# A change to a kernel

A Trainium2 kernel in raw Bass. Each change is traced through the code before it is run; then its result is given, and at the end why.

## The inputs

The reference program's inputs, by name, type and shape:

~~~text
x: float32 [4, 1024, 256]
ctx_768: float32 [4, 77, 192]
mask_BxS2_bk0: bool [4, 77]
L0_xattn_ln_x_g: float32 [192]
L0_xattn_ln_x_b: float32 [192]
L0_xattn_ln_l_g: float32 [256]
L0_xattn_ln_l_b: float32 [256]
L0_xattn_qn_g: float32 [64]
L0_xattn_kn_g: float32 [64]
L0_xattn_Wq: float32 [256, 256]
L0_xattn_Wkv: float32 [512, 192]
L0_xattn_Wlkv: float32 [512, 256]
L0_xattn_Wo: float32 [256, 256]
L0_xattn_bo: float32 [256]
L0_ffn_gate_w: float32 [64, 256]
L0_ffn_gate_bias: float32 [64]
L0_ffn_w_gate: float32 [64, 256, 128]
L0_ffn_w_up: float32 [64, 256, 128]
L0_ffn_w_down: float32 [64, 128, 256]
~~~

## The kernel

This version passes the check below. Parts that the changes do not touch are left out, as marked.

~~~python
from contextlib import ExitStack
import numpy as np
import concourse.bass as bass
from concourse import mybir
F32 = mybir.dt.float32
F32R = mybir.dt.float32r
BF16 = mybir.dt.bfloat16
U32 = mybir.dt.uint32
I32 = mybir.dt.int32
U8 = mybir.dt.uint8
ALU = mybir.AluOpType
ACT = mybir.ActivationFunctionType
AX = mybir.AxisListType
P = 128
B, S, D = 4, 1024, 256
NCTX, DCTX = 77, 192
H, DH = 4, 64
PR = H // 2
TPB = S // P
QT = 4
QW = QT * P
NKT = TPB + 1
NCP = NCTX + 1
NK = S + NCP
VW = DH + 1
VP = 3 * DH
NSC = 3
E, TOPK, G, TG, CAP = 64, 8, 8, 4, 256
EG = E // G
I = 128
ROUTE_SCALE = 2.5
NTOK = B * S
DUMP = CAP
ROW = D + 1 + E
LN_EPS = 1e-5
RMS_EPS = 1e-8
BIG = 1e30
MAGIC = 0x5F3759DF
SIDE = 3
RING = 8
JOIN_PARTS = 8
W_FREE = (16, 22, 39)
W_BUFS = W_FREE[-1]
NPR = 3
KEY_PAIRS = (NKT + 1) // 2
def key_order(b):
    return (0, 1, 2, 3, 4, 5, 6, 7, TPB) if b == 0 else (4, 5, 6, 7, 0, 1, 2, 3, TPB)
COST = {"z": {"act": 0.6}, "ln_turn": {"pe": 0.25, "act": 0.95}, "qk": {"pe": 1.75, "act": 1.2},
        "v": {"pe": 0.9, "act": 0.4, "dve": 0.7}, "rs": {"dve": 0.7}, "norm": {"pool": 1.8}, "norm_q": {"pool": 1.5},
        "hi": {"act": 1.7}, "lo": {"pool": 1.3}, "ql": {"pool": 1.8}, "q_turn": {"pe": 0.45, "act": 0.6},
        "k_turn": {"pe": 0.45, "act": 0.6}, "kv_done": {}, "stats": {"dve": 0.9}, "x_next": {},
        "max": {"pe": 0.45, "dve": 1.4}, "max_ctx": {"pe": 0.6, "dve": 0.5}, "neg": {"dve": 0.4},
        "qb": {"pe": 0.9, "act": 1.2}, "residual": {"pool": 3.2}, "proj": {"pe": 0.9, "dve": 1.1}, "store": {},
        "hn_scale": {"dve": 0.7}, "hn": {"act": 0.6}, "hn_turn": {"pe": 0.25, "act": 0.4},
        "logits": {"pe": 0.45, "act": 0.25}, "gates": {"dve": 0.9}, "group_sums": {"dve": 2.2}, "groups": {"dve": 0.9},
        "group_ids": {"dve": 0.9}, "mask_groups": {"dve": 1.2}, "bar_groups": {"dve": 0.9}, "best": {"dve": 0.9},
        "replace": {"dve": 1.2}, "chosen": {"dve": 0.8}, "count": {"dve": 0.8}, "pos": {"pe": 0.6, "dve": 0.9},
        "slots": {"dve": 1.5}, "slot_ids": {"dve": 0.4}, "weights": {"dve": 1.2}, "scale_weights": {"dve": 1.0},
        "scat": {"pool": 1.2}, "scale": {"dve": 1.3}, "lag": {}}
SCORES, VALUES, COPIES = {"pe": 0.95, "act": 1.2}, {"pe": 1.75}, {"act": 2.4}
SLOT = 2.4
STATS_PIECES = 9
CHOICE = ("gates", "group_sums", "groups", "group_ids", "mask_groups", "bar_groups", "best", "replace", "chosen",
          "count", "pos", "slots", "slot_ids", "weights", "scale_weights")
FILLS = 4
HALF_SCATTERS = 16 * QT * TOPK
PHASE = 2 * NKT * PR
KEY_PACE = 4
ROOM = 1
START = -60
HALVES = ((0, QT // 2), (QT // 2, QT))
LAST = (B - 1, 1, PR - 1)
def passes_of(blk):
    return HALVES if blk == LAST else ((0, QT),)
class Plan:
    def __init__(self):
        self.tasks, self.units, self.steps, self.blocks, self.passes = [], [], [], [], []
        self.slots, self.load, self.at, self.newest, self.routed = {}, {}, {}, {}, []
        order = [(b, x, pr) for b in range(B) for x in range(2) for pr in range(PR)]
        n_slots = PHASE * 2 * B
        last = n_slots - 2 * NKT
        for g in range(n_slots):
            if g < last:
                self.fill(g, SCORES if g % 2 == 0 else VALUES)
            else:
                self.fill(g, {e: (SCORES.get(e, 0.0) + VALUES.get(e, 0.0)) / 2 for e in ("pe", "act")})
            if g % (2 * NKT) == 2 * NKT - 1:
                self.fill(g, COPIES)
        steps = [(*blk, kt, *part) for blk in order for part in passes_of(blk) for kt in range(NKT)]
        value_slot = [2 * n + 1 if 2 * n + 1 < last else last + n - last // 2 for n in range(len(steps))]
        self.keys(0, START, START, 3)
        self.maxima((0, 0, 0), START, -3)
        for n, blk in enumerate(order[:-1]):
            self.scales(blk, 2 * NKT * (n + 1), 0, QT)
        for n, part in enumerate(HALVES):
            self.scales(LAST, last + NKT * (n + 1), *part)
        self.put(("residual", 0, 0), 0)
        for b in range(B):
            a = 2 * PHASE * b
            for n, blk in enumerate([(b, 0, 1), (b, 1, 0), (b, 1, 1)]):
                self.maxima(blk, a + 2 * NKT * n, a + 2 * NKT * (n + 1) - 4)
            if b + 1 < B:
                self.stats(b + 1, a - 10 if b else a)
                self.keys(b + 1, a, a + PHASE, KEY_PACE)
                self.maxima((b + 1, 0, 0), a + PHASE + 2 * NKT, a + 2 * PHASE - 4)
            for x in range(2):
                if (b, x) != (0, 0):
                    self.route((b, 0) if x else (b - 1, 1), a + PHASE * x + 4)
        for n, part in enumerate(HALVES):
            self.route((B - 1, 1), last + NKT * (n + 1), *part)
        for g in range(START, 0):
            for t in self.slots.get(g, ()):
                self.add(*t)
        self.add("scores", *steps[0])
        n = 0
        for g in range(n_slots):
            if (g % 2 == 0 or g >= last) and n + 1 < len(steps):
                self.add("scores", *steps[n + 1])
            done = value_slot[n] == g
            if done:
                self.add("values", *steps[n])
                n += 1
            for t in self.slots.get(g, ()):
                self.add(*t)
            if done and steps[n - 1][3] == NKT - 1:
                self.add("o_copy", *steps[n - 1][:3], *steps[n - 1][4:])
        for g in sorted(self.slots):
            if g >= n_slots:
                for t in self.slots[g]:
                    self.add(*t)
    def fill(self, g, cost):
        for e, c in cost.items():
            at = g
            while c > 0:
                have = self.load.get((e, at), 0.0)
                part = min(c, max(SLOT - have, 0.0))
                self.load[(e, at)] = have + part
                c -= part
                at += 1
    def put(self, t, first, after=(), room=ROOM):
        first = max([first, self.newest.get(t[0], first)] + [self.at[k] + hop for k, hop in after])
        cost = COST[t[0]]
        def over(g):
            return max([0.0] + [self.load.get((e, g), 0.0) + c - SLOT for e, c in cost.items()])
        g = min(range(first, first + room + 1), key=over)
        self.slots.setdefault(g, []).append(t)
        for e, c in cost.items():
            self.load[(e, g)] = self.load.get((e, g), 0.0) + c
        self.at[t] = self.newest[t[0]] = g
        return g
    def chain(self, tasks, first, after=(), pace=0):
        for n, t in enumerate(tasks):
            self.put(t, first + int(pace * n), after)
            after = [(t, 0 if n + 1 < len(tasks) and set(COST[tasks[n + 1][0]]) == set(COST[t[0]]) else 1)]
        return after
    def scales(self, blk, first, q0, q1):
        self.chain([("scale", *blk, q) for q in range(q0, q1)], first + 1, pace=1)
    def stats(self, b, first):
        self.put(("x_next", b), first, [(("z", b - 1, TPB), 1)])
        self.chain([("stats", b, n) for n in range(STATS_PIECES)], first, [(("x_next", b), 4)])
    def keys(self, b, first, free, pace):
        begin = max(first, self.at[("stats", b, STATS_PIECES - 1)] + 1 if b else first)
        for pair in range(KEY_PAIRS):
            tiles = key_order(b)[2 * pair:2 * pair + 2]
            for j in tiles:
                n = key_order(b).index(j)
                self.put(("z", b, j), begin + int(pace * n), [(("v", b, key_order(b)[n - 2]), 1)] if n >= 2 else [])
                self.put(("ln_turn", b, j), first, [(("z", b, j), 1)])
                read = [(("lo", b, pair - 2), 1), (("ql", b, pair - 2), 1)] if pair >= 2 else []
                self.put(("qk", b, j), first, [(("ln_turn", b, j), 1)] + read)
                self.put(("v", b, j), first, [(("qk", b, j), 1)])
            after = self.chain([("rs", b, pair, n) for n in range(4)], first, [(("v", b, tiles[-1]), 1)])
            after = self.chain([("norm", b, pair)] + ([("norm_q", b, pair)] if pair < KEY_PAIRS - 1 else []), first, after)
            turned = [(("k_turn", b, key_order(b)[2 * pair - 1]), 1), (("ql", b, pair - 1), 1)] if pair else []
            self.put(("hi", b, pair), first, after + turned)
            self.put(("lo", b, pair), first, [(("hi", b, pair), 1)])
            if pair < KEY_PAIRS - 1:
                late = free if tiles[0] < QT else first
                self.put(("ql", b, pair), late, [(("lo", b, pair), 0)])
                for j in tiles:
                    self.put(("q_turn", b, j), late, [(("hi", b, pair), 1)])
            for j in tiles:
                self.put(("k_turn", b, j), first, [(("lo", b, pair), 1)])
        self.put(("kv_done", b), first, [(("k_turn", b, TPB), 1), (("ql", b, KEY_PAIRS - 2), 0)])
    def maxima(self, blk, first, due):
        b, x, pr = blk
        halves = (0, 1) if b == 0 else (1, 0)
        tasks = [("max", b, x, pr, t, half) for half in halves for t in range(QT)]
        tasks += [("max_ctx", b, x, 2 * pr), ("max_ctx", b, x, 2 * pr + 1)]
        if first > 0:
            first = max(first, self.at[("kv_done", b)] + 1)
        pace = max(due - 3 - first, 0) / len(tasks)
        after = [(("neg", *self.last_blk), 1)] if first > 0 else []
        for n, t in enumerate(tasks):
            made = [(("k_turn", b, QT * t[5] + QT - 1 if t[0] == "max" else TPB), 1), (("q_turn", b, QT * x + QT - 1), 1)]
            self.put(t, first + int(pace * n), after + made, 1)
        self.put(("neg", *blk), first, [(tasks[-1], 1), (tasks[-3], 1)], 0)
        self.put(("qb", *blk), first, [(("neg", *blk), 1), (("ql", b, KEY_PAIRS - 2), 1)], 0)
        self.last_blk = blk
    def route(self, half, first, t0=0, t1=QT):
        b, x = half
        parts = [(t, t + 1) for t in range(t0, t1)] if t0 else [(t0, t1)]
        after = self.chain(self.route_tasks(b, x, t0, t1), first, [(("scale", b, x, PR - 1, t1 - 1), 1)])
        for part in parts:
            tasks = [(kind, b, x, *part) for kind in CHOICE]
            self.routed = self.chain(tasks, first, after + self.routed)
            for q in range(*part):
                for k in range(TOPK):
                    n = (q - part[0]) * TOPK + k
                    wait = n // 2 if (b, x) >= (B - 2, 1) else n
                    self.put(("scat", b, x, q, k), self.at[tasks[-1]] + 1 + wait, self.routed, 2)
    def add(self, kind, *args):
        if kind in ("ln_turn", "qk", "v", "q_turn", "k_turn", "max_ctx", "proj", "hn_turn", "logits", "pos"):
            self.units.append((kind, *args))
        if kind in ("max", "qb"):
            self.units += [(kind, *args, i) for i in range(2)]
        if kind == "scores":
            self.steps.append(args)
            if args[3] == 0:
                self.passes.append(args[:3] + args[4:])
                if args[4] == 0:
                    self.blocks.append(args[:3])
        self.tasks.append((kind, *args))
    def route_tasks(self, b, x, t0, t1):
        tiles = range(t0, t1)
        out = [("proj", b, x, t) for t in tiles]
        if t1 == QT:
            out.append(("store", b, x))
        out += [("hn_scale", b, x, n, t0, t1) for n in range(4)]
        out += [("hn", b, x, t) for t in tiles]
        if (b, x) != (B - 1, 1):
            out.append(("residual", b, 1) if x == 0 else ("residual", b + 1, 0))
        for t in tiles:
            out.append(("hn_turn", b, x, t))
            if t > t0:
                out.append(("logits", b, x, t - 1))
        return out + [("logits", b, x, t1 - 1)]
def build(nc, a, out):
    with ExitStack() as ctx:
        def sem(name):
            return ctx.enter_context(nc.semaphore(name))
        slot_rows = nc.dram_tensor("slot_rows", [E * CAP, ROW], F32).ap()
        odd_sum = nc.dram_tensor("odd_sum", [NTOK + DUMP, D], F32).ap()
        names = ["x_loaded", "ctx_loaded", "wqkv_in", "wkvx_in", "qk_g_in", "misc_in", "mask_loaded", "mask_made",
                 "const_made", "empty_made", "pads_made", "filled", "vec_step", "pool_step", "stats_done", "z_made", "unit_full",
                 "emptied_act", "emptied_vec", "squares_summed", "rs_made", "normed", "hi_made", "lo_made", "ql_made",
                 "kb_copied0", "kb_copied1", "neg_made", "scores_full", "probs_made", "values_done",
                 "o_copied", "o_scaled", "xres_loaded", "xres_based", "x2_stored", "hn_scaled", "hn_made", "sel_made",
                 "slots_made", "rows_made", "scattered0", "scattered1",
                 *[f"w_early{n}" for n in range(3)], *[f"w_loaded{n}" for n in range(W_BUFS)],
# ... lines 251 to 253 left out
def rsqrt(v, link, x, shifted, y, t, pieces=range(4)):
    if 0 in pieces:
        link(v.tensor_scalar(shifted, x.bitcast(U32), 1, None, ALU.logical_shift_right))
        link(v.tensor_scalar(y.bitcast(I32), shifted, -1.0, float(MAGIC), ALU.mult, ALU.add))
    for n in pieces:
        if n > 0:
            link(v.scalar_tensor_tensor(t, y, -0.5, y, ALU.mult, ALU.mult))
            link(v.tensor_tensor(t, t, x, ALU.mult))
            link(v.scalar_tensor_tensor(y, t, 1.5, y, ALU.add, ALU.mult))
def layernorm_stats(v, link, s, m, b, piece):
    eps_v, scale, scale2, half, shifted = (m[n] for n in ("st_v", "ln_s", "st_r", "st_t", "st_i"))
    mean, var = m["mv"][:, :, 0], m["mv"][:, :, 1]
    lat = slice(0, TPB)
# ... lines 267 to 275 left out
    elif piece == 3:
        for j in range(NKT):
            rj = P if j < TPB else NCTX
            i = v.bn_aggr(m["mv"][0:rj, j, :], m["bn"][0:rj, j, :])
        link(i)
    elif piece == 4:
        link(v.tensor_scalar(eps_v[:], var, LN_EPS, None, ALU.add))
        rsqrt(v, link, eps_v[:], shifted[:], scale[:], half[:], (0, 1))
    elif piece == 5:
        rsqrt(v, link, eps_v[:], shifted[:], scale[:], half[:], (2, 3))
    elif piece == 6:
        link(v.tensor_tensor(eps_v[:, lat], scale[:, lat], scale[:, lat], ALU.mult))
        link(v.tensor_tensor(eps_v[:, lat], eps_v[:, lat], var[:, lat], ALU.mult))
        link(v.tensor_scalar(eps_v[:, lat], eps_v[:, lat], LN_EPS, None, ALU.add))
        rsqrt(v, link, eps_v[:, lat], shifted[:, lat], scale2[:, lat], half[:, lat], (0,))
    elif piece == 7:
        rsqrt(v, link, eps_v[:, lat], shifted[:, lat], scale2[:, lat], half[:, lat], (1, 2))
    else:
        rsqrt(v, link, eps_v[:, lat], shifted[:, lat], scale2[:, lat], half[:, lat], (3,))
        link(v.tensor_tensor(scale[:, lat], scale[:, lat], scale2[:, lat], ALU.mult))
        v.scalar_tensor_tensor(m["ln_nb"][:], mean, -1.0, scale[:], ALU.mult, ALU.mult).then_inc(s["stats_done"], 1)
def program(nc, a, out, slot_rows, odd_sum, s, ctx):
    def sb(name, shape, dt=F32):
        return ctx.enter_context(nc.sbuf_tensor(name, shape, dt))
    with ExitStack() as first:
        def sb_first(name, shape, dt=F32):
            return first.enter_context(nc.sbuf_tensor(name, shape, dt))
        pool_mem = sb_first("pool", [P, PR * NKT * VP + TPB * D + 4 * 2 * D])
        K = [sb_first("K0", [P, H, NK], F32R), sb_first("K1", [P, H, NK], F32R)]
        Q0, Q1 = sb_first("Q0", [P, H, QW], F32R), [sb_first("Q1a", [P, H, QW], F32R), sb_first("Q1b", [P, H, QW], F32R)]
# ... lines 306 to 337 left out
    token_id = sb("token_id", [P, TPB])
    x_at, raw_at = PR * NKT * VP, PR * NKT * VP + TPB * D
    V = [pool_mem[:, 0:x_at].rearrange("p (g t d) -> p g t d", g=PR, t=NKT), V1[:]]
    den = sb("den", [P, QW])
# ... lines 342 to 346 left out
    mask_row = sb("mask_row", [1, B, NCP], F32R)
    bn = sb("bn", [P, NKT, 6])
    mv = sb("mv", [P, NKT, 2])
    st_v, st_t, st_r = (sb(n, [P, NKT]) for n in ("st_v", "st_t", "st_r"))
    st_i = sb("st_i", [P, NKT], U32)
    ln_s, ln_nb = sb("ln_s", [P, NKT]), sb("ln_nb", [P, NKT])
    z = sb("z", [P, 2, D])
    lnT = sb("lnT", [P, 2, 2, P])
# ... lines 355 to 377 left out
    ps_s = ctx.enter_context(nc.psum_tensor("ps_s", [P, NSC, QW], F32))
    ps_o = ctx.enter_context(nc.psum_tensor("ps_o", [P, 2, QW], F32))
    ps_u = ctx.enter_context(nc.psum_tensor("ps_u", [P, SIDE, 512], F32))
    m = locals()
    def parts(t, count, size):
        return [t[:, size * n:size * (n + 1)] for n in range(count)]
    w_at = parts(pool_2, 8, 3 * D) + parts(K0_2, 5, 3 * D) + parts(Q1a_2, 2, 3 * D) + parts(QL1a_2, 1, 3 * D)
    w_at += parts(Q0_2, 2, 3 * D) + parts(QL0_2, 1, 3 * D) + parts(sq_2, 1, 3 * D) + parts(st_2, 2, 3 * D)
    w_at += parts(K1_2, 5, 3 * D) + parts(Kb_2, 5, 3 * D) + parts(probs_2, 4, 3 * D) + parts(Q1b_2, 2, 3 * D)
    w_at += parts(qbT1_2, 1, 3 * D)
    xr = parts(wqkv_2, 2, 2 * ROW) + parts(wkvx_2, 1, 2 * ROW) + parts(rows0_2, 2, 2 * ROW)
    xr += parts(rows1_2, 2, 2 * ROW) + parts(qbT0_2, 1, 2 * ROW)
    xr = [k.rearrange("p (t r) -> p t r", t=2) for k in xr]
    y_out = [k.rearrange("p (t d) -> p t d", t=2) for k in parts(V1_2, 6, 2 * D) + parts(oT_2, 2, 2 * D)]
    xT = [k.rearrange("p (c q) -> p c q", c=2) for k in parts(QL1b_2, 2, 2 * CAP)]
    silu, hid = parts(xres_2, 4, CAP)[0:2], parts(xres_2, 4, CAP)[2:4]
    row_ids = sb("row_ids", [P, RING, 2], U32)
    ps_x, ps_g, ps_y = (k.rearrange("p b (t q) -> p b t q", t=2) for k in (ps_s[:, 0:2], ps_u[:, 0:2], ps_o[:, 0:2]))
    slots_dram = slot_rows.rearrange("(e p t) r -> e p t r", p=P, t=2)
    plan = Plan()
    units, steps, blocks = plan.units, plan.steps, plan.blocks
    unit_no = {u: i for i, u in enumerate(units)}
    step_no = {u: i for i, u in enumerate(steps)}
    block_no = {u: i for i, u in enumerate(blocks)}
    pass_no = {u: i for i, u in enumerate(plan.passes)}
    logit_units = [u for u in units if u[0] == "logits"]
    turn_units = [u for u in units if u[0] == "hn_turn"]
    pos_units = [u for u in units if u[0] == "pos"]
    part_no = {(*u[1:3], q): n for n, u in enumerate(pos_units) for q in range(u[3], u[4])}
    def owner(u):
        return "vec" if u[0] in ("max", "max_ctx", "proj", "pos") else "act"
    emptied = []
    for i, u in enumerate(units):
        emptied.append(sum(owner(w) == owner(u) for w in units[:i + 1]))
    def bank(u):
        return ps_u[:, unit_no[u] % SIDE, :]
    def wait_full(eng, u):
        eng.wait_ge(s["unit_full"], unit_no[u] + 1)
    def wait_empty(eng, u):
        eng.wait_ge(s["emptied_" + owner(u)], emptied[unit_no[u]])
    def wait_pass(eng, blk, q0, q1):
        eng.wait_ge(s["values_done"], NKT * (pass_no[(*blk, q0, q1)] + 1))
    def wait_block(eng, blk):
        wait_pass(eng, blk, *passes_of(blk)[-1])
    def rows_of(j):
        return P if j < TPB else NCTX
    def queries(b, x):
        return (Q0, QL0) if x == 0 else (Q1[b % 2], QL1[b % 2])
    quarters = st[:].rearrange("p c a (g e) d -> p (c a g) (e d)", e=2).rearrange("p k (f d) -> p k f d", f=4)
    def raw_pairs(at):
        return raw[:, at % 2].rearrange("p c a (g e) d -> p (c a g) e d", e=2)
    def made(b, j, each=NKT, of=1):
        return each * b + key_order(b).index(j) // of
    def of_tiles(pair):
        return slice(0, 4 * PR) if pair < KEY_PAIRS - 1 else slice(2 * PR, 3 * PR)
    def ql_count(at):
        return (KEY_PAIRS - 1) * (at // KEY_PAIRS) + min(at % KEY_PAIRS + 1, KEY_PAIRS - 1)
    def keys_of(pair):
        return slice(2 * PR, of_tiles(pair).stop)
    def norms(r, at, pair):
        flat = r[:, at % 2].rearrange("p c a h -> p (c a h)")
        return flat if pair < KEY_PAIRS - 1 else flat[:, 2 * H:3 * H]
    x_dram = a["x"].rearrange("(b t p) d -> b p t d", b=B, p=P)
    out_dram = out[0:NTOK, :].rearrange("(b t p) d -> b p t d", b=B, p=P)
    empty = rows[0][:, 0:2, :]
    with ExitStack() as inner, nc.Block() as block:
        inner.enter_context(nc.allow_non_contiguous_dma(reason="small constants"))
        @block.sync
        def _(sp):
            def fill_slots(half):
                mine = slice(half * E // 2, (half + 1) * E // 2)
                sp.dma_start(slot_rows.rearrange("(e p t) r -> p e (t r)", p=P, t=2)[:, mine, :],
                             empty.rearrange("p t r -> p (t r)").unsqueeze(1).to_broadcast([P, E // 2, 2 * ROW])
                             ).then_inc(s["filled"], 16)
            def copy_kb(b, pr):
                for h in range(2 * pr, 2 * pr + 2):
                    high = slice(0, DH) if h % 2 == 0 else slice(DH, 2 * DH)
                    sp.dma_start(Kb[0:DH, h, 0:NK].bitcast(F32), K[b % 2][high, h, :].bitcast(F32)
                                 ).then_inc(s[f"kb_copied{pr}"], 16)
# ... lines 457 to 471 left out
            for t in plan.tasks:
                kind = t[0]
                if kind == "kv_done":
                    b = t[1]
                    wait_empty(sp, ("k_turn", b, NKT - 1))
                    if b:
                        wait_block(sp, (b - 1, 1, 0))
                    copy_kb(b, 0)
                    if b == 0:
                        copy_kb(0, 1)
                elif kind == "o_copy" and t[2:4] == (1, 1):
                    b = t[1]
                    if b + 1 < B:
                        wait_block(sp, t[1:4])
                        copy_kb(b + 1, 1)
                    if b == B - 2:
                        sp.wait_ge(s["z_made"], NKT * B)
                        sp.wait_ge(s["lo_made"], KEY_PAIRS * B)
                        sp.wait_ge(s["ql_made"], (KEY_PAIRS - 1) * B)
                        for e in range(W_FREE[0]):
                            sp.dma_start(w_at[e], a["wexp"][e]).then_inc(s["w_early0"], 16)
                elif kind == "o_copy" and t[1:4] == (B - 1, 0, PR - 1):
                    wait_block(sp, t[1:4])
                    sp.wait_ge(s["squares_summed"], NKT * B)
                    for e in range(W_FREE[0], W_FREE[1]):
                        sp.dma_start(w_at[e], a["wexp"][e]).then_inc(s["w_early1"], 16)
                elif kind == "store":
                    b, x = t[1:]
                    wait_empty(sp, ("proj", b, x, QT - 1))
                    sp.dma_start(out_dram[b][:, QT * x:QT * x + QT, :], xres[:]).then_inc(s["x2_stored"], 16)
                elif kind == "residual":
                    b, x = t[1:]
                    before = 2 * b + x
                    if before:
                        sp.wait_ge(s["x2_stored"], 16 * before)
                        sp.wait_ge(s["hn_made"], QT * before)
                    sp.dma_start(xres[:], x_dram[b][:, QT * x:QT * x + QT, :]).then_inc(s["xres_loaded"], 16)
                elif kind == "x_next":
                    b = t[1]
                    sp.wait_ge(s["z_made"], NKT * b)
                    sp.dma_start(xin, x_dram[b]).then_inc(s["x_loaded"], 16)
                    sp.dma_start(xctx[:], a["ctx"][b]).then_inc(s["ctx_loaded"], 16)
                    if b == 1:
# ... lines 515 to 517 left out
                        sp.dma_start(odd_sum.rearrange("(p t) d -> p t d", p=P),
                                     rows[1][:, 0:1, 0:D].to_broadcast([P, (NTOK + DUMP) // P, D])
                                     ).then_inc(s["filled"], 16)
            wait_block(sp, (B - 1, 1, PR - 1))
            for e in range(W_FREE[1], W_FREE[2]):
                sp.dma_start(w_at[e], a["wexp"][e]).then_inc(s["w_early2"], 16)
            def load_rows(e):
                sp.dma_start(xr[e % RING], slots_dram[e]).then_inc(s[f"x_in{e % RING}"], 16)
# ... lines 526 to 537 left out
        def _(pool):
            n_pool = 0
            def link(ins):
                nonlocal n_pool
                n_pool += 1
                ins.then_inc(s["pool_step"], 1)
                pool.wait_ge(s["pool_step"], n_pool)
            link(pool.memset(ident[:], 0.0))
            pool.affine_select(out=ident[:], in_=ident[:], compare_op=ALU.not_equal, fill=1.0, base=0,
                               pattern=[[-1, P]], channel_multiplier=1).then_inc(s["const_made"], 1)
            pool.memset(rows[1][:], 0.0)
# ... lines 549 to 557 left out
            link(pool.memset(ones[:], 1.0))
            pool.affine_select(out=tri[:], in_=ones[:], compare_op=ALU.is_gt, fill=0.0, base=0, pattern=[[1, P]],
                               channel_multiplier=-1)
            pool.iota(slot_base[:], pattern=[[CAP, E]], base=1, channel_multiplier=0,
# ... lines 562 to 566 left out
            def scatter(b, x, q, k):
                n = part_no[(b, x, q)]
                if k == 0:
                    pool.wait_ge(s["slots_made"], n + 1)
                    pool.wait_ge(s["rows_made"], n + 1)
                    pool.wait_ge(s["hn_made"], QT * (2 * b + x) + q + 1)
                    pool.wait_ge(s["filled"], 16 * FILLS)
                pool.indirect_dma_start(
                    out=slot_rows, out_offset=bass.IndirectOffsetOnAxis(ap=slot_idx[x][:, q, k:k + 1], axis=0),
                    in_=rows[x][:, q, :], in_offset=None, bounds_check=E * CAP - 1,
                    oob_is_err=False).then_inc(s[f"scattered{x}"], 16)
            for t in plan.tasks:
# ... lines 579 to 608 left out
                elif kind == "ql":
# ... lines 610 to 614 left out
                    if b > x:
                        wait_full(pool, ("qb", b - 1 - x, x, PR - 1, 1))
                    for i in range(2):
                        mine = slice(PR * i, PR * (i + 1))
# ... lines 619 to 650 left out
        def _(pe):
            def free_bank(u):
                if unit_no[u] >= SIDE:
                    wait_empty(pe, units[unit_no[u] - SIDE])
            pe.wait_ge(s["const_made"], 1)
            for t in plan.tasks:
# ... lines 657 to 699 left out
                elif kind == "max":
                    b, x, pr, tile, half = t[1:]
                    if (x, pr) == (0, 0):
                        wait_empty(pe, ("k_turn", b, QT * half + QT - 1))
                        wait_empty(pe, ("q_turn", b, QT - 1))
                    for i in range(2):
# ... lines 706 to 726 left out
                elif kind == "qb":
                    b, x, pr = t[1:]
                    pe.wait_ge(s["neg_made"], 2 * PR * b + PR * x + pr + 1)
                    pe.wait_ge(s["ql_made"], (KEY_PAIRS - 1) * (b + 1))
                    for hh in range(2):
# ... lines 732 to 755 left out
                elif kind == "values":
# ... lines 757 to 759 left out
                    if kt == 0:
                        if n == 0:
                            pe.wait_ge(s["pads_made"], 4)
                        else:
                            pe.wait_ge(s["o_copied"], pass_no[(b, x, pr, q0, q1)])
                    for hh in range(2):
                        pe.wait_ge(s["probs_made"], 2 * n + hh + 1)
# ... lines 767 to 769 left out
                elif kind == "proj":
                    b, x, tile = t[1:]
                    pe.wait_ge(s["o_scaled"], QT * block_no[(b, x, PR - 1)] + tile + 1)
                    if (b, x, tile) == (0, 0, 0):
                        pe.wait_ge(s["misc_in"], 16 * 4)
# ... lines 775 to 784 left out
                elif kind == "logits":
                    n = logit_units.index(t)
                    wait_empty(pe, ("hn_turn",) + t[1:])
                    for c in range(2):
                        i = pe.matmul(bank(t)[:, 0:E], hnT[:, n % 2, c, :], gate[:, c, :],
                                      start=(c == 0), stop=(c == 1))
                    i.then_inc(s["unit_full"], 1)
                elif kind == "pos":
                    n = pos_units.index(t)
                    if n == 0:
                        pe.wait_ge(s["const_made"], 2)
                    pe.wait_ge(s["sel_made"], n + 1)
                    first, end = t[3:]
                    for tile in range(first, end):
# ... lines 799 to 804 left out
            def turn(e):
                pe.wait_ge(s[f"x_in{e % RING}"], 16 * (e // RING + 1))
                if e >= 2:
                    pe.wait_ge(s["turned_copied"], e - 1)
                for k in range(2):
                    for t in range(2):
                        i = pe.transpose(ps_x[:, e % 2, k, t * P:(t + 1) * P], xr[e % RING][:, t, k * P:(k + 1) * P],
                                         ident[:])
                i.then_inc(s["rows_turned"], 1)
# ... lines 814 to 828 left out
            def down(e):
                pe.wait_ge(s["h_made"], e + 1)
                if e >= 2:
                    pe.wait_ge(s["y_made"], e - 1)
                for t in range(2):
                    i = pe.matmul(ps_y[:, e % 2, t, :], hid[e % 2][:, t * P:(t + 1) * P],
                                  w_at[e % W_BUFS][:, 4 * I:4 * I + D], start=True, stop=True)
                i.then_inc(s["y_full"], 1)
# ... lines 837 to 846 left out
        def _(act):
            for t in plan.tasks:
# ... lines 849 to 890 left out
                elif kind == "v":
                    b, j = t[1:]
                    rj = rows_of(j)
                    if j == key_order(b)[0] and b >= 2:
                        wait_block(act, (b - 2, 1, PR - 1))
                    v_pairs = V[b % 2].rearrange("p g t (k d) -> p g t k d", d=DH)
                    act.activation(v_pairs[0:rj, :, j, 0:3:2, :], bank(t)[0:rj, 0:D].rearrange(
                        "p (g k d) -> p g k d", g=PR, k=2), ACT.Copy).then_inc(s["emptied_act"], 1)
                elif kind == "hi":
                    b, pair = t[1:]
# ... lines 901 to 905 left out
                    if pair < KEY_PAIRS - 1:
                        act.activation(quarters[:, 0:2 * PR, 1:3, :], raw_pairs(at)[:, 0:2 * PR], ACT.Copy)
                    mine = of_tiles(pair)
                    act.activation(quarters[:, mine, 0:4:3, :], raw_pairs(at)[:, mine], ACT.Copy
                                   ).then_inc(s["hi_made"], 1)
                elif kind == "q_turn":
                    b, j = t[1:]
                    dst, _ = queries(b, j // QT)
                    at = j % QT
                    if b and j == 0:
                        wait_block(act, (b - 1, 0, PR - 1))
                    act.activation(dst[:, :, at * P:(at + 1) * P], bank(t).rearrange("p (h q) -> p h q", h=H), ACT.Copy
                                   ).then_inc(s["emptied_act"], 1)
# ... lines 919 to 933 left out
                elif kind == "scores":
                    b, x, pr, kt, q0, q1 = t[1:]
                    n, mine = step_no[t[1:]], slice(P * q0, P * q1)
                    if n >= NPR:
                        act.wait_ge(s["values_done"], n - NPR + 1)
                    if b == 0 and kt == TPB:
                        act.wait_ge(s["mask_made"], 1)
                    rk = rows_of(kt)
                    for hh in range(2):
                        u = 2 * n + hh
                        act.wait_ge(s["scores_full"], u + 1)
                        if kt < TPB:
                            act.activation(probs[:, n % NPR, hh, mine], ps_s[:, u % NSC, mine], ACT.Exp
                                           ).then_inc(s["probs_made"], 1)
                        else:
                            act.activation(probs[0:rk, n % NPR, hh, mine], ps_s[0:rk, u % NSC, mine], ACT.Exp,
                                           bias=mask_bias[:, b:b + 1]).then_inc(s["probs_made"], 1)
                elif kind == "o_copy":
                    b, x, pr, q0, q1 = t[1:]
                    n, mine = block_no[t[1:4]], slice(P * q0, P * q1)
                    wait_pass(act, t[1:4], q0, q1)
                    if pr == 0 and n:
                        wait_full(act, ("proj", *blocks[n - 1][:2], QT - 1))
                    if n:
                        act.wait_ge(s["o_scaled"], QT * n)
                    for hh in range(2):
                        own, other = slice(DH * hh, DH * (hh + 1)), slice(DH * (1 - hh), DH * (2 - hh))
                        act.activation(oT[own, pr, mine], ps_o[own, hh, mine], ACT.Copy)
                        i = act.activation(den[own, mine], ps_o[other, hh, mine], ACT.Copy)
                    i.then_inc(s["o_copied"], 1)
                elif kind == "hn":
                    b, x, tile = t[1:]
                    part = [q0 for q0, q1 in passes_of((b, x, PR - 1))]
                    if tile in part:
                        act.wait_ge(s["hn_scaled"], 2 * b + x + 1 + part.index(tile))
                    if tile == 0:
                        if b == 0:
                            act.wait_ge(s["filled"], 16 * FILLS)
                        else:
                            act.wait_ge(s[f"scattered{x}"], HALF_SCATTERS * b)
                    act.activation(rows[x][:, tile, 0:D], xres[:, tile, :], ACT.Identity,
                                   scale=c_y[:, tile:tile + 1], bias=c_nb[:, tile:tile + 1]).then_inc(s["hn_made"], 1)
                elif kind == "hn_turn":
                    n = turn_units.index(t)
                    if n >= 2:
                        wait_full(act, logit_units[n - 2])
                    act.activation(hnT[:, n % 2, :, :], bank(t)[:, 0:2 * P].rearrange("p (c q) -> p c q", c=2),
                                   ACT.Copy).then_inc(s["emptied_act"], 1)
                elif kind == "logits":
                    b, x, tile = t[1:]
                    if tile == 0 and 2 * b + x:
                        act.wait_ge(s["sel_made"], 2 * b + x)
                    act.activation(th[:, tile, :], bank(t)[:, 0:E], ACT.Tanh, scale=0.5
                                   ).then_inc(s["emptied_act"], 1)
            def copy(e):
                act.wait_ge(s["rows_turned"], e + 1)
                if e >= 2:
                    act.wait_ge(s["gate_up"], e - 1)
                act.activation(xT[e % 2], ps_x[:, e % 2, :, :], ACT.Copy).then_inc(s["turned_copied"], 1)
            def gate_of(e):
                act.wait_ge(s["gate_up"], e + 1)
                if e >= 2:
                    act.wait_ge(s["h_made"], e - 1)
                act.activation(silu[e % 2], ps_g[:, e % 2, 0, :], ACT.Silu).then_inc(s["silu_made"], 1)
            copy(0)
            copy(1)
            gate_of(0)
# ... lines 1001 to 1005 left out
        def _(v):
            n_vec = 0
            def link(ins):
                nonlocal n_vec
                n_vec += 1
                ins.then_inc(s["vec_step"], 1)
                v.wait_ge(s["vec_step"], n_vec)
# ... lines 1013 to 1027 left out
            n_part = 0
            for t in plan.tasks:
                kind = t[0]
                if kind in ("max_ctx", "proj", "pos"):
                    wait_full(v, t)
                if kind in CHOICE:
                    b, x = t[1:3]
                    tiles = slice(*t[3:])
# ... lines 1036 to 1040 left out
                elif kind == "v":
# ... lines 1042 to 1044 left out
                    c0 = 0 if j < TPB else 1
                    v.tensor_reduce(rs_v[:, pair % 2, c0:2, key_order(b).index(j) % 2, :],
                                    sq[:, at % 2, H * c0:2 * H, :].rearrange("p (c h) d -> p c h d", h=H), AX.X, ALU.add
                                    ).then_inc(s["squares_summed"], 1)
                elif kind == "rs":
                    b, pair, piece = t[1:]
                    at = KEY_PAIRS * b + pair
                    r, y, half, shifted = (norms(k, at, pair) for k in (rs_v, rs_y, rs_t, rs_i))
                    if piece == 0:
                        v.wait_ge(s["squares_summed"], NKT * b + min(2 * pair + 2, NKT))
                        if at >= 2:
                            v.wait_ge(s["normed"], at - 1)
                        link(v.tensor_scalar(r, r, 1.0 / DH, RMS_EPS ** 2, ALU.mult, ALU.max))
                    rsqrt(v, link, r, shifted, y, half, (piece,))
                    if piece == 3:
                        v.sem_inc(s["rs_made"], 1)
# ... lines 1061 to 1093 left out
                elif kind == "hn_scale":
# ... lines 1095 to 1100 left out
                    if piece == 3:
                        v.scalar_tensor_tensor(c_nb[:, t0:t1], mvC[:, t0:t1, 0], -1.0, c_y[:, t0:t1], ALU.mult, ALU.mult
                                               ).then_inc(s["hn_scaled"], 1)
                elif kind == "gates":
                    n_part += 1
                    wait_empty(v, ("logits", b, x, tiles.stop - 1))
                    link(v.tensor_scalar(sc_, th[:, tiles, :], 1.0, 0.5, ALU.add, ALU.mult))
                    link(v.tensor_tensor(sfc_, sc_, gate_bias[:].unsqueeze(1).to_broadcast([P, n_tiles, E]), ALU.add))
# ... lines 1109 to 1157 left out
                elif kind == "count":
                    for q in range(*t[3:]):
                        i = v.tensor_tensor(carry[:, q + 1, :], carry[:, q, :], selb[:, q, :], ALU.add)
                        if q < tiles.stop - 1:
                            link(i)
                    i.then_inc(s["sel_made"], 1)
                elif kind == "pos":
                    if n_part == 1:
# ... lines 1166 to 1170 left out
                elif kind == "slots":
                    wait_empty(v, ("pos", *t[1:]))
                    v.wait_ge(s["sel_made"], n_part)
                    if tiles.stop == QT:
                        link(v.tensor_copy(carry[:, 0, :], carry[:, QT, :]))
# ... lines 1176 to 1198 left out
            def hidden(e):
                v.wait_ge(s["silu_made"], e + 1)
                if e >= 2:
                    v.wait_ge(s["y_full"], e - 1)
                v.tensor_tensor(hid[e % 2], silu[e % 2], ps_g[:, e % 2, 1, :], ALU.mult).then_inc(s["h_made"], 1)
            def weigh(e):
                r = e % RING
                v.wait_ge(s["y_full"], e + 1)
                if e >= RING:
                    v.wait_ge(s[f"added{e % 2}"], 32 * ((e - RING) // 2 + 1))
                for t in range(2):
                    v.tensor_scalar(y_out[r][:, t, :], ps_y[:, e % 2, t, :], xr[r][:, t, D + 1 + e:D + 2 + e], None, ALU.mult)
                v.tensor_copy(row_ids[:, r, :].unsqueeze(2), xr[r][:, :, D:D + 1]).then_inc(s["y_made"], 1)
# ... lines 1212 to 1216 left out
def kernel(x, ctx_768, mask_BxS2_bk0, L0_xattn_ln_x_g, L0_xattn_ln_x_b, L0_xattn_ln_l_g, L0_xattn_ln_l_b,
# ... lines 1218 to 1221 left out
    def chunks(wt, rows):
        return wt.reshape(-1, rows, wt.shape[-1]).transpose(1, 0, 2)
# ... lines 1224 to 1247 left out
    for name, value in data.items():
        arrays[f"in_{name}"] = np.ascontiguousarray(value)
        aps[name] = nc.dram_tensor(f"in_{name}", value.shape, mybir.dt.from_np(value.dtype),
                                   kind="ExternalInput").ap()
    out = nc.dram_tensor("out_rows", (NTOK + DUMP, D), F32, kind="ExternalOutput").ap()
# ... lines 1253 to 1256 left out
~~~

## The check

Each version is built for the chip and then run in the instruction-level simulator with its race detector on. The run must end, and the outputs must be finite and agree with the reference within bounds. A version can fail by a data race, a semaphore race, a deadlock, NaN or inf, wrong values, a read of memory that it has not written, or a refusal by the build. The simulator fills memory that was never written with NaN and refuses most reads of bytes that still belong to an earlier tile. The race detector takes semaphore waits and drains, with what follows from them, as order. Queue order serves between TensorE's matmuls and transposes, except in the row-tile case below; on another engine it does not order a compute instruction's write after an earlier compute instruction's read, whatever the distance. It also counts as data races, when nothing orders them, two engines on one PSUM bank and 32-partition quadrant, reads included; two matmuls from different row tiles of one tiling mode into one bank and quadrant; and two Pool instructions in which different Q7 cores both read or both write the same 16 partitions, the cores being counted from each operand's start partition. A wait on an engine's compute instruction covers its earlier compute instructions. Most reads of SBUF or PSUM bytes last written under another tensor's name are refused, padding included.

## Change 1, to the kernel above

~~~diff
--- before.py
+++ after.py
@@ -62,6 +62,7 @@
 STATS_PIECES = 9
 CHOICE = ("gates", "group_sums", "groups", "group_ids", "mask_groups", "bar_groups", "best", "replace", "chosen",
           "count", "pos", "slots", "slot_ids", "weights", "scale_weights")
+ROUTING = ("proj", "store", "hn_scale", "hn", "residual", "hn_turn", "logits", *CHOICE)
 FILLS = 4
 HALF_SCATTERS = 16 * QT * TOPK
 PHASE = 2 * NKT * PR
@@ -69,31 +70,36 @@
 ROOM = 1
 START = -60
 HALVES = ((0, QT // 2), (QT // 2, QT))
-LAST = (B - 1, 1, PR - 1)
 def passes_of(blk):
-    return HALVES if blk == LAST else ((0, QT),)
+    b, x, pr = blk
+    return HALVES if b == B - 1 and pr == PR - 1 else ((0, QT),)
 class Plan:
     def __init__(self):
         self.tasks, self.units, self.steps, self.blocks, self.passes = [], [], [], [], []
         self.slots, self.load, self.at, self.newest, self.routed = {}, {}, {}, {}, []
         order = [(b, x, pr) for b in range(B) for x in range(2) for pr in range(PR)]
         n_slots = PHASE * 2 * B
-        last = n_slots - 2 * NKT
-        for g in range(n_slots):
-            if g < last:
-                self.fill(g, SCORES if g % 2 == 0 else VALUES)
-            else:
-                self.fill(g, {e: (SCORES.get(e, 0.0) + VALUES.get(e, 0.0)) / 2 for e in ("pe", "act")})
-            if g % (2 * NKT) == 2 * NKT - 1:
-                self.fill(g, COPIES)
-        steps = [(*blk, kt, *part) for blk in order for part in passes_of(blk) for kt in range(NKT)]
-        value_slot = [2 * n + 1 if 2 * n + 1 < last else last + n - last // 2 for n in range(len(steps))]
+        steps, value_slot = [], []
+        for n, blk in enumerate(order):
+            split = passes_of(blk)
+            for i, part in enumerate(split):
+                steps += [(*blk, kt, *part) for kt in range(NKT)]
+                if len(split) == 1:
+                    value_slot += [2 * NKT * n + 2 * kt + 1 for kt in range(NKT)]
+                else:
+                    value_slot += [2 * NKT * n + NKT * i + kt for kt in range(NKT)]
+            for g in range(2 * NKT * n, 2 * NKT * (n + 1)):
+                if len(split) == 1:
+                    self.fill(g, SCORES if g % 2 == 0 else VALUES)
+                else:
+                    self.fill(g, {e: (SCORES.get(e, 0.0) + VALUES.get(e, 0.0)) / 2 for e in ("pe", "act")})
+            self.fill(2 * NKT * (n + 1) - 1, COPIES)
         self.keys(0, START, START, 3)
         self.maxima((0, 0, 0), START, -3)
-        for n, blk in enumerate(order[:-1]):
-            self.scales(blk, 2 * NKT * (n + 1), 0, QT)
-        for n, part in enumerate(HALVES):
-            self.scales(LAST, last + NKT * (n + 1), *part)
+        for n, blk in enumerate(order):
+            split = passes_of(blk)
+            for i, (q0, q1) in enumerate(split):
+                self.scales(blk, 2 * NKT * n + 2 * NKT * (i + 1) // len(split), q0, q1)
         self.put(("residual", 0, 0), 0)
         for b in range(B):
             a = 2 * PHASE * b
@@ -104,19 +110,20 @@
                 self.keys(b + 1, a, a + PHASE, KEY_PACE)
                 self.maxima((b + 1, 0, 0), a + PHASE + 2 * NKT, a + 2 * PHASE - 4)
             for x in range(2):
-                if (b, x) != (0, 0):
-                    self.route((b, 0) if x else (b - 1, 1), a + PHASE * x + 4)
-        for n, part in enumerate(HALVES):
-            self.route((B - 1, 1), last + NKT * (n + 1), *part)
+                if (b, x) != (0, 0) and (b, x) != (B - 1, 1):
+                    self.route((b, 0) if x else (b - 1, 1), a + PHASE * x + 4, 0, QT)
+        for x in range(2):
+            for i, (q0, q1) in enumerate(HALVES):
+                self.route((B - 1, x), 2 * PHASE * (B - 1) + PHASE * (x + 1) + NKT * (i - 1), q0, q1)
         for g in range(START, 0):
             for t in self.slots.get(g, ()):
                 self.add(*t)
         self.add("scores", *steps[0])
         n = 0
         for g in range(n_slots):
-            if (g % 2 == 0 or g >= last) and n + 1 < len(steps):
+            done = value_slot[n] == g
+            if (not done or value_slot[n - 1] == g - 1) and n + 1 < len(steps):
                 self.add("scores", *steps[n + 1])
-            done = value_slot[n] == g
             if done:
                 self.add("values", *steps[n])
                 n += 1
@@ -151,7 +158,9 @@
     def chain(self, tasks, first, after=(), pace=0):
         for n, t in enumerate(tasks):
             self.put(t, first + int(pace * n), after)
-            after = [(t, 0 if n + 1 < len(tasks) and set(COST[tasks[n + 1][0]]) == set(COST[t[0]]) else 1)]
+            nxt = tasks[n + 1][0] if n + 1 < len(tasks) else ""
+            hurried = t[1] == B - 1 and t[0] in ROUTING and nxt not in ("hn_turn", "logits", "pos")
+            after = [(t, 0 if nxt and (hurried or set(COST[nxt]) == set(COST[t[0]])) else 1)]
         return after
     def scales(self, blk, first, q0, q1):
         self.chain([("scale", *blk, q) for q in range(q0, q1)], first + 1, pace=1)
@@ -197,9 +206,9 @@
         self.put(("neg", *blk), first, [(tasks[-1], 1), (tasks[-3], 1)], 0)
         self.put(("qb", *blk), first, [(("neg", *blk), 1), (("ql", b, KEY_PAIRS - 2), 1)], 0)
         self.last_blk = blk
-    def route(self, half, first, t0=0, t1=QT):
+    def route(self, half, first, t0, t1):
         b, x = half
-        parts = [(t, t + 1) for t in range(t0, t1)] if t0 else [(t0, t1)]
+        parts = [(t, t + 1) for t in range(t0, t1)] if x and t0 else [(t0, t1)]
         after = self.chain(self.route_tasks(b, x, t0, t1), first, [(("scale", b, x, PR - 1, t1 - 1), 1)])
         for part in parts:
             tasks = [(kind, b, x, *part) for kind in CHOICE]
@@ -228,7 +237,7 @@
             out.append(("store", b, x))
         out += [("hn_scale", b, x, n, t0, t1) for n in range(4)]
         out += [("hn", b, x, t) for t in tiles]
-        if (b, x) != (B - 1, 1):
+        if t1 == QT and (b, x) != (B - 1, 1):
             out.append(("residual", b, 1) if x == 0 else ("residual", b + 1, 0))
         for t in tiles:
             out.append(("hn_turn", b, x, t))
@@ -400,6 +409,7 @@
     step_no = {u: i for i, u in enumerate(steps)}
     block_no = {u: i for i, u in enumerate(blocks)}
     pass_no = {u: i for i, u in enumerate(plan.passes)}
+    scaled_no = {(*k[1:3], k[4]): n for n, k in enumerate(t for t in plan.tasks if t[0] == "hn_scale" and t[3] == 3)}
     logit_units = [u for u in units if u[0] == "logits"]
     turn_units = [u for u in units if u[0] == "hn_turn"]
     pos_units = [u for u in units if u[0] == "pos"]
@@ -490,7 +500,7 @@
                         sp.wait_ge(s["ql_made"], (KEY_PAIRS - 1) * B)
                         for e in range(W_FREE[0]):
                             sp.dma_start(w_at[e], a["wexp"][e]).then_inc(s["w_early0"], 16)
-                elif kind == "o_copy" and t[1:4] == (B - 1, 0, PR - 1):
+                elif kind == "o_copy" and t[1:4] == (B - 1, 0, PR - 1) and t[5] == QT:
                     wait_block(sp, t[1:4])
                     sp.wait_ge(s["squares_summed"], NKT * B)
                     for e in range(W_FREE[0], W_FREE[1]):
@@ -963,9 +973,8 @@
                     i.then_inc(s["o_copied"], 1)
                 elif kind == "hn":
                     b, x, tile = t[1:]
-                    part = [q0 for q0, q1 in passes_of((b, x, PR - 1))]
-                    if tile in part:
-                        act.wait_ge(s["hn_scaled"], 2 * b + x + 1 + part.index(tile))
+                    if (b, x, tile) in scaled_no:
+                        act.wait_ge(s["hn_scaled"], scaled_no[(b, x, tile)] + 1)
                     if tile == 0:
                         if b == 0:
                             act.wait_ge(s["filled"], 16 * FILLS)
@@ -982,7 +991,7 @@
                 elif kind == "logits":
                     b, x, tile = t[1:]
                     if tile == 0 and 2 * b + x:
-                        act.wait_ge(s["sel_made"], 2 * b + x)
+                        act.wait_ge(s["sel_made"], sum(u[1:3] < (b, x) for u in pos_units))
                     act.activation(th[:, tile, :], bank(t)[:, 0:E], ACT.Tanh, scale=0.5
                                    ).then_inc(s["emptied_act"], 1)
             def copy(e):
~~~

### Trace

1. The hunks in order.
 - `ROUTING` is a new tuple of task kinds.
 - `passes_of` now splits (3,0,1) and (3,1,1); `LAST` goes.
 - `steps`, `value_slot`, the fills and the scales are rebuilt per block.
 - The in-loop `route` skips (3,0); both halves of batch 3 are routed by part after the loop.
 - The emission rule for `scores` changes.
 - `chain` uses hop 0 for batch-3 routing.
 - `route` cuts parts singly only when `x and t0`.
 - `residual` is appended only when `t1 == QT`.
 - `scaled_no` is new and numbers the `hn_scaled` increments.
 - SP's second weight load asks `t[5] == QT`.
 - ACT's `hn` wait and its `logits` wait on `sel_made` are recounted.

 No buffer, shape or bank is added.

2. Emission order. PHASE = 36, `n_slots` = 288, and blocks span 18 slots. At g=0 `value_slot[0]` = 1, so not done: scores[1]. At g=1 done, and `value_slot[-1]` = 287 is not 0, so only values[0]. Block 13 = (3,0,1) starts at 234. At g=232 its first score is added, and g=233 is the last value of block 12. At g=234 done, with previous slot 233 = g-1, so the second score and the first value go out. This repeats to 251, which emits the first score of block 14. At g=252 the next value slot is 253, so a score; at 253 the previous slot is 251, so no score. Block 15 runs 270 to 287 the same way, entered from 269. `n` reaches `len(steps)` only at g=287, so the index never overruns. Each score appears once, before its values.

3. Does the split of (3,0,1) break the ps_o handoff? PE waits `o_copied >= pass_no[...]` at kt 0, and ACT increments once per pass. The second pass of block 13 has pass number 14 and waits for 14 copies, which includes the first half's. So PE does not write the ps_o banks while ACT still reads them. `values_done` counts steps and `wait_pass` multiplies pass numbers by NKT, so those agree.

4. `oT` and `den`. Both half passes wait `o_scaled >= QT * n` with n=13, and each writes its own `mine` columns. The next block (3,1,0) waits for 56 scales and for proj (3,0,3) to be full. That proj comes from the second route, from about slot 255; the copy is at 269, so it comes earlier in task order. `scale` tasks start at 244 and 253, after copies at 242 and 251. The `scale` body is left out and cannot be checked.

5. `hn` waits. An hn_scale task is (kind, b, x, piece, t0, t1), so `k[4]` is t0 and the filter `t[3] == 3` selects exactly the task that does `.then_inc(s["hn_scaled"], 1)`. Before (3,0) there are six such tasks, so (3,0,0) waits 7, (3,0,2) waits 8, (3,1,0) waits 9, (3,1,2) waits 10. Numbers follow `plan.tasks`, the order in which DVE issues them.

6. Does the store or reload of `xres` come too early? First half: proj 0 and 1, hn 0 and 1, no store and no residual. Second half: proj 2 and 3, then `store`, which waits for proj 3 emptied. The `residual` for (3,1) waits `x2_stored` of 112 and `hn_made` of 28, thus all four hn reads of (3,0). Had the first half carried the residual it would have appeared twice; `t1 == QT` stops that.

7. Routing parts. (3,0) gets (0,2) and (2,4). `count` on (2,4) takes carry 2 and writes carry 3 and 4; `slots` copies carry QT to 0 only when `tiles.stop == QT`, so the second part continues the first. `sel_made` rises once per part: six before (3,0), eight before (3,1). ACT's `th` overwrite at (3,1,0) now waits 8, where `2 * b + x` = 7 would have missed the second part. `part_no` and PE's `n + 1` come from the same pos order. `sc_`'s definition is left out.

8. hnT. Per half the order is turn, turn, logits, logits. ACT's turn n waits logits n-2, and PE's logits waits its own turn emptied. In the second half turn n=2 of the half waits logits 0, emitted before it. The first half's logits fall near 251, the second's turns near 257. No cycle.

9. Could hop 0 put a task before one it needs? In `put`, `first` is at least the predecessor's slot, and `setdefault(g, []).append(t)` places a later put after it in that slot. The relation holds with hop 0. `nxt` empty still yields 1.

10. Could the earlier routing deadlock through `rows[0]`? `hn` (3,0,0), now near slot 249, waits `scattered0` of 1536, all scatters of (2,0). Those start after `scale_weights` (2,0) plus 1 and spread one per slot for 32, ending near 245 if the choice ends near 212. Close, so the slot order needs a second look.

11. If `hn` preceded the last of these scatters, ACT would only stall: they wait on (2,0)'s DVE and ACT results, already earlier. A cycle needs Pool to block first on something behind that `hn`. Later scatters are put after these in any case; the only other such Pool task is `residual` (3,1), no earlier than slot 255, since scale 3 is at 254 or later; keys of a fifth batch do not exist. A cycle would thus need the choice of (2,0) to end at about 222, some ten slots later than its load suggests (about 24 units of DVE work from 185, beside two maxima sets). Closed by that margin, though it is an estimate.

12. (3,1) logits wait for the count of (3,0,2,4). That choice starts near 264 and should end near 275; logits (3,1,0) need scales at 280 and 281, so fall past 282. The needed count precedes it.

13. SP weights. Without `t[5] == QT` entries 16 to 21 would be loaded twice. They lie over Q0, QL0, sq and st. `wait_block` takes the last pass of (3,0,1), so PE has finished every read of Q0 in both halves; `squares_summed` is waited too. Blocks of x=1 use Q1. Loading at slot 251 is safe.

14. Left-out readers of split blocks: the `qb` copy into its buffer, the DVE `scale` wait and the `hn_scale` waits. A wait by a fixed (0, QT) key would break, but printed helpers go through `passes_of`; no verdict can rest on unseen lines. Batch 3's x=1 half keeps the same parts as earlier, and those per-part paths serve x=0 by index.

15. Weighing: no printed line gives a certain fault. The riskiest access is `th` rewritten by (3,1) after two choices of (3,0); `sum(u[1:3] < (b, x) for u in pos_units)` closes it. Next is the early `hn` against the scatters of (2,0), closed by the scattered0 wait and by the slot margin before `residual`. Forecast: the version passes; the leftover risk is a hang from task order or a hidden per-block key.

Verdict before the run: it passes the check (chance of passing: 80 in 100).

### Result

The version passed the check.

## Why change 1 passed

A near version failed with a data race:

~~~text
RaceCondition: Single-core race (core 0)
WRITE(again3) without proper synchronization with prior op WRITE(again3) that updates w_early1 to 16, but this WRITE only waited on w_early1 >= 0. Both are SDMA packets (numbered per (queue, engine) ring, over the whole run, in the order their producers registered them): prior is packets on HWDGE queue of SP (qSPDynamicHW) engines 0,1,2,3,4,5,6,7,8,9,10,11,12,13,14,15 (#70 on engine 0); current is packets on HWDGE queue of SP (qSPDynamicHW) engines 0,1,2,3,4,5,6,7,8,9,10,11,12,13,14,15 (#76 on engine 0): same ring (engine 0), but no packet from #70 up to (not including) #76 carries DMB or WB,  [cut]
[cut]
~~~

From that version to this one:

~~~diff
--- before.py
+++ after.py
@@ -501,5 +501,5 @@
                         for e in range(W_FREE[0]):
                             sp.dma_start(w_at[e], a["wexp"][e]).then_inc(s["w_early0"], 16)
-                elif kind == "o_copy" and t[1:4] == (B - 1, 0, PR - 1):
+                elif kind == "o_copy" and t[1:4] == (B - 1, 0, PR - 1) and t[5] == QT:
                     wait_block(sp, t[1:4])
                     sp.wait_ge(s["squares_summed"], NKT * B)
~~~

The split of (3,0,1) makes the plan emit two `o_copy` tasks for that block, with `q1` of 2 and 4. SP's branch was keyed on `t[1:4] == (B - 1, 0, PR - 1)` alone, so it would run twice. In an `o_copy` task `t[5]` is `q1`, so `t[5] == QT` admits only the second.

`wait_block` does not separate the two firings: both wait for the last pass and for `squares_summed`, then issue `range(W_FREE[0], W_FREE[1])`, six loads of entries 16 to 21. The near version differs only by lacking `t[5] == QT`. Its message names two SP writes of `again3`, the first taking `w_early1` to 16, packets #70 and #76, six apart on one ring. That likely pairs a load with its own repeat. The second had waited only for `w_early1 >= 0`.

The deciding rule, in the message and in the Trainium skill's page "DMA: Bandwidth & Descriptors", is that one ring does not order two DMA writes; a completion semaphore does. Both writes carry the same bytes, yet `w_early1` would also count 192 for 96. Its readers are left out.

Before the change the unsplit (3,0,1) gave one `o_copy`, so the bare key fired once.

On a chip. No chip run of this version is shown, and a pass in the simulator leaves that open.

The trace in hindsight. The forecast was right. Step 13 decided it: it saw that without `t[5] == QT` entries 16 to 21 "would be loaded twice", which the near run shows as a race. Step 13 did not name it as an unordered write, and step 15 ranked `th` as the riskiest access instead.

One number is off: step 11's "about 24 units of DVE work" recounts to 22.9 (4.4 for proj, 2.8 for `hn_scale`, 15.7 for the choice), which does not weaken its margin.

The slot ends in steps 8, 10, 11 and 12 were estimates, and the Pool `residual` of step 11 and the readers of step 14 rest on left-out lines. The pass settles those doubts for the simulator only.

To carry over. When a block is split into several passes, check every branch on a task emitted once per pass, as `o_copy` is, that is keyed on the block alone: a DMA it issues will be issued once per pass, so one meant to be issued once needs a test for one pass.
